# A change to a kernel

A Trainium2 kernel in raw Bass. Each change is traced through the code before it is run; then its result is given, and at the end why.

## The inputs

The reference program's inputs, by name, type and shape:

~~~text
x: float32 [16, 256, 512]
ctx_512: float32 [16, 256, 256]
fside_BxSxS_0: float32 [16, 256, 256]
L0_xattn_a_ln1_g: float32 [512]
L0_xattn_a_ln1_b: float32 [512]
L0_xattn_a_ln2_g: float32 [256]
L0_xattn_a_ln2_b: float32 [256]
L0_xattn_a_Wq: float32 [512, 512]
L0_xattn_a_bq: float32 [512]
L0_xattn_a_Wk: float32 [256, 512]
L0_xattn_a_bk: float32 [512]
L0_xattn_a_Wv: float32 [256, 512]
L0_xattn_a_bv: float32 [512]
L0_xattn_a_Wo: float32 [512, 512]
L0_xattn_a_bo: float32 [512]
L0_xattn_v_ln1_g: float32 [512]
L0_xattn_v_ln1_b: float32 [512]
L0_xattn_v_ln2_g: float32 [256]
L0_xattn_v_ln2_b: float32 [256]
L0_xattn_v_Wq: float32 [512, 512]
L0_xattn_v_bq: float32 [512]
L0_xattn_v_Wk: float32 [256, 512]
L0_xattn_v_bk: float32 [512]
L0_xattn_v_Wv: float32 [256, 512]
L0_xattn_v_bv: float32 [512]
L0_xattn_v_Wo: float32 [512, 512]
L0_xattn_v_bo: float32 [512]
L0_xattn_ln_g: float32 [512]
L0_xattn_ln_b: float32 [512]
L0_xattn_fc_W: float32 [512, 512]
L0_xattn_fc_b: float32 [512]
~~~

## The kernel

This version passes the check below. Parts that the changes do not touch are left out, as marked.

~~~python
from contextlib import ExitStack
import concourse.bass as bass
from concourse import mybir
F32 = mybir.dt.float32
F32R = mybir.dt.float32r
ALU = mybir.AluOpType
ACT = mybir.ActivationFunctionType
AX_X = mybir.AxisListType.X
P = 128
EPS = 1e-5
MODS = ("a", "v")
VECTORS = [((m, n), f"L0_xattn_{MODS[m]}_{n}") for m in (0, 1) for n in ("ln1_g", "ln2_g", "bq", "bk", "bv")]
VECTORS += [(n, f"L0_xattn_{n}") for n in ("ln_g", "ln_b")]
NORM_ROWS = ("ln1_b", "ln1_g", "ln2_b", "ln2_g")
def build(nc, a):
    B, S, D = a["x"].shape
    D2 = a["ctx_512"].shape[2]
    E = a["L0_xattn_a_Wq"].shape[1]
    DC, EC, D2C = D // P, E // P, D2 // P
    T = S // P
    TILES = 2 * T
    PAIRS = B // 2
    ROWS = TILES * P
    SCALE = float(E) ** -0.5
# ... lines 25 to 32 left out
    with ctx:
        def sb(name, shape, dt=F32, stack=ctx):
            return stack.enter_context(nc.sbuf_tensor(name, shape, dt))
        def sem(name):
            return ctx.enter_context(nc.semaphore(name))
        prod = [ctx.enter_context(nc.psum_tensor(f"prod{k}", [P, 512], F32)) for k in range(4)]
        turn = [ctx.enter_context(nc.psum_tensor(f"turn{k}", [P, 512], F32)) for k in range(4)]
        M_hi = sb("M_hi", [P, 2, DC, D2], F32R)
        M_lo = sb("M_lo", [P, 2, DC, D2], F32R)
        WA_hi = sb("WA_hi", [P, 2, D2C, D], F32R)
        WA_lo = sb("WA_lo", [P, 2, D2C, D], F32R)
        fc_hi = sb("fc_hi", [P, DC, D], F32R)
        fc_lo = sb("fc_lo", [P, DC, D], F32R)
        c_row = sb("c_row", [P, D])
        f_row = sb("f_row", [P, D])
        ident = sb("ident", [P, P])
        ones = sb("ones", [P, P])
        vec = sb("vec", [P, 48])
        cols = sb("cols", [P, 34])
        u_col = sb("u_col", [P, 2, D2C])
        w_row = sb("w_row", [P, 2, D])
        r0 = sb("r0", [P, TILES, 2])
        r0_scratch = sb("r0_scratch", [P, 2, EC])
        minus_half = sb("minus_half", [P, TILES])
        eps = sb("eps", [P, TILES])
        x_bn = sb("x_bn", [P, TILES, 6])
# ... lines 59 to 82 left out
        yn = sb("yn", [P, 2, D])
        first = ExitStack()
        WqT = [sb(f"WqT{m}", [P, EC, D], stack=first) for m in (0, 1)]
        M_scaled = sb("M_scaled", [P, 2, DC, D2], stack=first)
        bk_rep = sb("bk_rep", [P, 2, EC, P], stack=first)
        vec_rows = sb("vec_rows", [64, P], stack=first)
        norm_rows = sb("norm_rows", [P, 2, 2 * D + 2 * D2], stack=first)
        WkT_b2 = sb("WkT_b2", [P, 2, EC, D2], stack=first)
        WkT = [sb(f"WkT{m}", [P, EC, D2], stack=first) for m in (0, 1)]
        first.close()
        z2r_hi = sb("z2r_hi", [P, 2, TILES, D2], F32R)
        z2r_lo = sb("z2r_lo", [P, 2, TILES, D2], F32R)
        z1T_hi = sb("z1T_hi", [P, DC, ROWS], F32R)
# ... lines 96 to 102 left out
        b2_rows = sb("b2_rows", [P, 2, D2], stack=second)
# ... lines 104 to 108 left out
        fcW = y
        WqT_b1 = probs[:].rearrange("p b m t s -> p (b m t s)").rearrange("p (c e) -> p c e", c=EC)
# ... lines 111 to 118 left out
        def vec_cols(key):
            at, c = vec_at[key]
            return vec[:, at:at + c]
        def col(kind, m, k0=0, k1=4):
            at = (kind * 2 + m) * 4
            return cols[:, at + k0:at + k1]
        def r0_col(m):
            return cols[:, 32 + m:33 + m]
        G1S, BQ, BK, BV = range(4)
        C_STEPS, F_STEPS = 2 + 2 * EC, 1 + DC
        b1_row, g1_row = [[norm_rows[:, m, k * D:(k + 1) * D] for m in (0, 1)] for k in (0, 1)]
        b2_row, g2_row = [[norm_rows[:, m, 2 * D + k * D2:2 * D + (k + 1) * D2] for m in (0, 1)] for k in (0, 1)]
        ld = {k: sem(k + "_loaded") for k in ("vec", "WqT0", "WqT1", "WkT0", "WkT1", "WvT0", "WvT1", "Wo0", "Wo1", "b2_rows", "fc_b",
                                              "fcW", "norm_rows0", "norm_rows1", "rows")}
        zeroed = sem("zeroed")
        ident_ready = sem("ident_ready")
        ones_ready = sem("ones_ready")
        vec_turned = sem("vec_turned")
        vec_ready = sem("vec_ready")
        g1s_ready = sem("g1s_ready")
        products = sem("products")
        sums = sem("sums")
        bias_cols = sem("bias_cols")
        bk_rep_ready = sem("bk_rep_ready")
        r0_sums = sem("r0_sums")
        dots = sem("dots")
        bv_ready = sem("bv_ready")
        row_sums = sem("row_sums")
        M_scaled_done = sem("M_scaled_done")
        M_full = sem("M_full")
        M_hi_done = sem("M_hi_done")
        M_lo_done = sem("M_lo_done")
        w_full = sem("w_full")
        w_ready = sem("w_ready")
        u_full = sem("u_full")
        u_ready = sem("u_ready")
# ... lines 155 to 159 left out
        fc_hi_done = sem("fc_hi_done")
        fc_lo_done = sem("fc_lo_done")
# ... lines 162 to 177 left out
        zx_full, zx_hi, zx_lo = sem("zx_full"), sem("zx_hi"), sem("zx_lo")
# ... lines 179 to 204 left out
        def wait(eng, s, pair, per, n):
            v = pair * per + n
            if not isinstance(v, int) or v > 0:
                eng.wait_ge(s, v)
# ... lines 209 to 221 left out
        def _(sp):
            def load_x(p):
                for b in (0, 1):
                    sp.dma_start(x_in[:, b * T:(b + 1) * T, :].rearrange("p t d -> p (t d)"),
                                 x_rows[p, :, b, :]).then_inc(x_loaded, 16)
            def load_ctx(p, m):
                sp.dma_start(z2[:, m, :, :].rearrange("p (b t) d -> p b (t d)", b=2),
                             ctx_rows[m][p, :, :, :]).then_inc(ctx_loaded[m], 16)
            def load_res(p):
                for b in (0, 1):
                    sp.dma_start(x_res[:, b * T:(b + 1) * T, :].rearrange("p t d -> p (t d)"),
                                 x_rows[p, :, b, :]).then_inc(res_loaded, 16)
            def weight(dst, src, s):
                sp.dma_start(dst[:], src.rearrange("(c p) n -> p c n", p=P)).then_inc(s, 16)
            def row(dst, src, s):
                sp.dma_start(dst, src[None, :].to_broadcast([P, src.shape[0]])).then_inc(s, 16)
            sp.dma_start(vec_rows[0:NVEC, :], a["vectors"]).then_inc(ld["vec"], 16)
            for m in (0, 1):
                weight(WkT[m], a[f"WkT{m}"], ld[f"WkT{m}"])
                if m == 0:
                    weight(WqT[m], a[f"WqT{m}"], ld[f"WqT{m}"])
                row(norm_rows[:, m, :], a["norm_rows"][m, :], ld[f"norm_rows{m}"])
            weight(WqT[1], a["WqT1"], ld["WqT1"])
            load_x(0)
            for m in (0, 1):
                load_ctx(0, m)
            for m in (0, 1):
                weight(WvT[m], a[f"WvT{m}"], ld[f"WvT{m}"])
# ... lines 250 to 259 left out
            def body(i, back, front, norms):
                X, Y, Z = i, i + 1, i + 2
                if norms:
                    wait(sp, zc_full, Y, 4, 4)
                    wait(sp, z2r_lo_done, Y, 2, 2)
                    for m in (0, 1):
                        load_ctx(Z, m)
                    if not isinstance(i, int) or i + 3 < PAIRS:
                        wait(sp, z1_ready, Z, 4, 4)
                        load_x(i + 3)
                if not back:
                    sp.wait_ge(WA_full, 4)
                    load_res(0)
                if back:
                    if front:
                        wait(sp, y_ready, X, 4, 4)
                        load_res(Y)
                    for b in (0, 1):
                        wait(sp, out_ready, X, 4, (b + 1) * T)
                        sp.dma_start(out_rows[X, :, b, :],
                                     y[:, b * T:(b + 1) * T, :].rearrange("p t d -> p (t d)")).then_inc(stored[b], 16)
# ... lines 281 to 290 left out
        def _(pe):
            def mm(out, l, r, start, stop):
                return nc.tensor.matmul(out, l, r, start=start, stop=stop)
            pe.wait_ge(ld["vec"], 16)
            pe.wait_ge(ident_ready, 1)
            nc.tensor.transpose(turn[3][:, 0:NVEC], vec_rows[0:NVEC, :], ident[0:NVEC, 0:NVEC]).then_inc(vec_turned, 1)
            for m in (0, 1):
                pe.wait_ge(ld[f"WkT{m}"], 16)
                pe.wait_ge(ld[f"WqT{m}"], 16)
                for j in range(DC):
                    k = m * DC + j
                    if k >= 4:
                        pe.wait_ge(M_scaled_done, k - 3)
                    for e in range(EC):
                        last = mm(prod[k % 4][:, 0:D2], WqT[m][:, e, j * P:(j + 1) * P], WkT[m][:, e, :],
                                  e == 0, e == EC - 1)
                    last.then_inc(M_full, 1)
            pe.wait_ge(vec_ready, 1)
            for m in (0, 1):
                pe.wait_ge(bk_rep_ready, m + 1)
                for e in range(EC):
                    last = mm(turn[2 + m][:], bk_rep[:, m, e, :], WqT[m][:, e, :], e == 0, e == EC - 1)
                last.then_inc(w_full, 1)
            pe.wait_ge(M_lo_done, 2 * DC)
            pe.wait_ge(w_ready, 2)
            def key_terms():
                pe.wait_ge(ones_ready, 1)
                for m in (0, 1):
                    pe.wait_ge(bias_cols, m + 3)
                    for j in range(D2C):
                        for e in range(EC):
                            mm(prod[m][:, j:j + 1], WkT[m][:, e, j * P:(j + 1) * P], col(BQ, m, e, e + 1),
                               e == 0, e == EC - 1)
                    pe.wait_ge(r0_sums, m + 1)
                    mm(prod[m][:, 2:3], ones[:], r0_col(m), True, True).then_inc(u_full, 1)
            def output_weights():
                for m in (0, 1):
                    pe.wait_ge(ld[f"WvT{m}"], 16)
                    pe.wait_ge(ld[f"Wo{m}"], 16)
                    for j in range(D2C):
                        k = m * D2C + j
                        wait(pe, zc_lo, 0, 4, k + 1)
                        for e in range(EC):
                            last = mm(turn[k][:], WvT[m][:, e, j * P:(j + 1) * P], Wo[m][:, e, :], e == 0, e == EC - 1)
                        last.then_inc(WA_full, 1)
                wait(pe, exp_done, 0, 8, 2)
                pe.wait_ge(row_sums, F_STEPS + C_STEPS)
                mm(prod[0][:], ones[:], c_row[:], True, True).then_inc(rows_full, 1)
                wait(pe, exp_done, 0, 8, 4)
                mm(prod[1][:], ones[:], f_row[:], True, True).then_inc(rows_full, 1)
            def body(i, back, front, norms):
                X, Y = i, i + 1
                def turn_z1(k):
                    if k == 0:
                        wait(pe, z1_ready, Y, 4, 4)
                    wait(pe, pt_lo, X, 4, k + 1)
                    for n in range(TILES):
                        last = nc.tensor.transpose(turn[k][:, n * P:(n + 1) * P], z1[:, n, k * P:(k + 1) * P], ident[:])
                    last.then_inc(zx_full, 1)
                def context(k):
                    b, m = divmod(k, 2)
# ... lines 352 to 365 left out
                def project(k):
                    m, j = divmod(k, D2C)
                    if back:
                        wait(pe, c_lo, X, 4, k + 1)
                    elif k < 2:
                        pe.wait_ge(u_ready, k + 1)
                    for c in range(DC):
                        if k == 0:
                            wait(pe, zx_lo, Y, 4, c + 1)
# ... lines 375 to 413 left out
                def turn_y(n):
                    wait(pe, yn_ready, X, 4, n + 1)
                    if front:
                        wait(pe, zc_lo, Y, 4, n + 1)
                    for c in range(DC):
                        last = nc.tensor.transpose(turn[n][:, c * P:(c + 1) * P], yn[:, n % 2, c * P:(c + 1) * P], ident[:])
                    last.then_inc(yt_full, 1)
                def linear(n):
                    wait(pe, yt_lo, X, 4, n + 1)
                    if front:
                        wait(pe, exp_done, Y, 8, 2 * n + 2)
                    for c in range(DC):
                        l = (share_hi[:, n, c * P:(c + 1) * P], share_lo[:, n, c * P:(c + 1) * P])
                        for q, (ll, rr) in enumerate(passes(*l, fc_hi[:, c, :], fc_lo[:, c, :])):
                            last = mm(prod[n][:], ll, rr, c == 0 and q == 0, c == DC - 1 and q == 2)
                    last.then_inc(h_full, 1)
# ... lines 430 to 449 left out
                    for k in range(4):
                        project(k)
                        turn_z2(k)
                for n in range(4):
                    if back:
                        output(n)
                        if n >= 2:
                            turn_y(n - 2)
                for k in range(4):
                    if front:
                        scores(k)
                    if back and k < 2:
                        turn_y(k + 2)
                if not back:
                    output_weights()
                for n in range(4):
                    if back:
                        if isinstance(i, int) and (i, n) == (0, 0):
                            pe.wait_ge(fc_lo_done, DC)
                        linear(n)
                    if front and n > 0:
                        turn_probs(n - 1)
                if front:
# ... lines 473 to 475 left out
        def _(act):
            def hi(out, in_, **kw):
                return nc.scalar.activation(out, in_, ACT.Identity if "bias" in kw else ACT.Copy, **kw)
            def hi_M(m, j):
                act.wait_ge(M_scaled_done, m * DC + j + 1)
                hi(M_hi[:, m, j, :], M_scaled[:, m, j, :]).then_inc(M_hi_done, 1)
            def sum_products(kind, m, n):
                act.wait_ge(products, n)
                for e in range(EC):
                    slot = WkT_b2[:, m, e, :] if kind == BK else WqT_b1[:, e, :]
                    nc.scalar.activation(slot, slot, ACT.Copy, accum_out=col(kind, m, e, e + 1)).then_inc(sums, 1)
            def repeat_bk(m):
                act.wait_ge(ones_ready, 1)
                act.wait_ge(bias_cols, m + 1)
                for e in range(EC):
                    last = hi(bk_rep[:, m, e, :], ones[:], scale=col(BK, m, e, e + 1))
                last.then_inc(bk_rep_ready, 1)
            sum_products(BK, 0, 1)
            hi_M(0, 0)
            hi_M(0, 1)
            sum_products(BK, 1, 2)
            repeat_bk(0)
            hi_M(0, 2)
            hi_M(0, 3)
            sum_products(BQ, 0, 3)
            repeat_bk(1)
            for j in range(DC):
                hi_M(1, j)
            sum_products(BQ, 1, 4)
            def hi_fc():
                act.wait_ge(ld["fcW"], 16)
                for c in range(DC):
                    hi(fc_hi[:, c, :], fcW[:, c, :], scale=vec_cols("ln_g")[:, c:c + 1]).then_inc(fc_hi_done, 1)
            def hi_WA():
                for m in (0, 1):
# ... lines 511 to 518 left out
            def body(i, back, front, norms):
                X, Y = i, i + 1
# ... lines 521 to 590 left out
        def _(dve):
            def lo(out, in_, h):
                return nc.vector.tensor_tensor(out, in_, h.bitcast(F32), ALU.subtract)
            def lo_scaled(out, in_, s, h):
                return nc.vector.scalar_tensor_tensor(out, in_, s, h.bitcast(F32), ALU.mult, ALU.subtract)
            def x_bn_stats(p):
                wait(dve, x_loaded, p, 32, 32)
                for n in range(TILES):
                    nc.vector.bn_stats(x_bn[:, n, :], x_in[:, n, :]).then_inc(x_bn_done, 1)
            def x_bn_wait(p):
                wait(dve, x_bn_done, p, 4, 4)
            def x_bn_aggr():
                for n in range(TILES):
                    nc.vector.bn_aggr(x_mv[:, n, :], x_bn[:, n, :]).then_inc(x_stats, 1)
            def norm_x(p, n):
                wait(dve, x_rstd_done, p, 1, 1)
                nc.vector.tensor_scalar(z1[:, n, :], x_in[:, n, :], x_mv[:, n, 0:1], x_rstd[:, n:n + 1],
                                        ALU.subtract, ALU.mult).then_inc(z1_ready, 1)
            def ctx_bn_stats(p, m):
                wait(dve, ctx_loaded[m], p, 16, 16)
                for n in range(TILES):
                    nc.vector.bn_stats(ctx_bn[:, m, n, :], z2[:, m, n, :]).then_inc(ctx_bn_done, 1)
            def ctx_bn_wait(p, m):
                wait(dve, ctx_bn_done, p, 8, 4 * m + 4)
            def ctx_bn_aggr(m):
                for n in range(TILES):
                    nc.vector.bn_aggr(ctx_mv[:, m, n, :], ctx_bn[:, m, n, :]).then_inc(ctx_stats, 1)
            def norm_ctx(p, m):
                wait(dve, ctx_rstd_done, p, 2, m + 1)
                for n in range(TILES):
                    nc.vector.tensor_scalar(z2[:, m, n, :], z2[:, m, n, :], ctx_mv[:, m, n, 0:1],
                                            ctx_rstd[:, m, n:n + 1], ALU.subtract, ALU.mult).then_inc(z2_ready, 1)
            nc.vector.memset(ones[:], 1.0).then_inc(ones_ready, 1)
            dve.wait_ge(vec_turned, 1)
            nc.vector.tensor_copy(vec[:, 0:NVEC], turn[3][:, 0:NVEC]).then_inc(vec_ready, 1)
            dve.wait_ge(vec_ready, 1)
            for m in (0, 1):
                nc.vector.tensor_scalar(col(G1S, m), vec_cols((m, "ln1_g")), SCALE, None, ALU.mult).then_inc(g1s_ready, 1)
            dve.wait_ge(g1s_ready, 2)
            def lo_M(k):
                m, j = divmod(k, DC)
                dve.wait_ge(M_hi_done, k + 1)
                lo(M_lo[:, m, j, :], M_scaled[:, m, j, :], M_hi[:, m, j, :]).then_inc(M_lo_done, 1)
            for k in range(2 * DC):
                m, j = divmod(k, DC)
                dve.wait_ge(ld[f"norm_rows{m}"], 16)
                dve.wait_ge(M_full, k + 1)
                nc.vector.scalar_tensor_tensor(M_scaled[:, m, j, :], prod[k % 4][:, 0:D2], col(G1S, m, j, j + 1),
                                               g2_row[m], ALU.mult, ALU.mult).then_inc(M_scaled_done, 1)
                if k == 3:
                    x_bn_stats(0)
                    x_bn_wait(0)
                    x_bn_aggr()
                if k >= 4:
                    lo_M(k - 4)
            for n in range(TILES):
                norm_x(0, n)
            for k in range(DC, 2 * DC):
                lo_M(k)
            for m in (0, 1):
                ctx_bn_stats(0, m)
                ctx_bn_wait(0, m)
                ctx_bn_aggr(m)
            for m in (0, 1):
                dve.wait_ge(w_full, m + 1)
                nc.vector.scalar_tensor_tensor(w_row[:, m, :], turn[2 + m][:], SCALE, g1_row[m], ALU.mult,
                                               ALU.mult).then_inc(w_ready, 1)
            for m in (0, 1):
                norm_ctx(0, m)
            for m in (0, 1):
                dve.wait_ge(bias_cols, m + 3)
                nc.vector.tensor_tensor_reduce(r0_scratch[:, m, :], col(BK, m), col(BQ, m), 1.0, 0.0, ALU.mult, ALU.add,
                                               r0_col(m)).then_inc(r0_sums, 1)
            def key_terms():
                for m in (0, 1):
                    dve.wait_ge(u_full, m + 1)
                    for n in range(TILES):
                        nc.vector.tensor_scalar(r0[:, n, m:m + 1], prod[m][:, 2:3], SCALE, None, ALU.mult)
                    nc.vector.scalar_tensor_tensor(u_col[:, m, :], prod[m][:, 0:D2C], SCALE, vec_cols((m, "ln2_g")),
                                                   ALU.mult, ALU.mult).then_inc(u_ready, 1)
            row_steps = [0]
            def row_step(op, *args):
                if row_steps[0]:
                    dve.wait_ge(row_sums, row_steps[0])
                op(*args).then_inc(row_sums, 1)
                row_steps[0] += 1
# ... lines 677 to 689 left out
                    nc.vector.tensor_tensor(col(BV, m), col(BV, m), vec_cols((m, "bv")), ALU.add).then_inc(bv_ready, 1)
# ... lines 691 to 697 left out
            def output_row(k):
# ... lines 699 to 703 left out
                if half == 0:
                    dve.wait_ge(ld[f"Wo{m}"], 16)
                    dve.wait_ge(bv_ready, m + 1)
                for e in (2 * half, 2 * half + 1):
                    row_step(nc.vector.scalar_tensor_tensor, c_row[:], Wo[m][:, e, :], col(BV, m, e, e + 1),
                             c_row[:], ALU.mult, ALU.add)
            def lo_fc():
                for c in range(DC):
                    dve.wait_ge(fc_hi_done, c + 1)
                    lo_scaled(fc_lo[:, c, :], fcW[:, c, :], vec_cols("ln_g")[:, c:c + 1], fc_hi[:, c, :]).then_inc(fc_lo_done, 1)
            def output_weights():
                for m in (0, 1):
                    for j in range(D2C):
                        k = m * D2C + j
                        dve.wait_ge(WA_hi_done, k + 1)
                        lo_scaled(WA_lo[:, m, j, :], turn[k][:], vec_cols((m, "ln2_g"))[:, j:j + 1],
                                  WA_hi[:, m, j, :]).then_inc(WA_lo_done, 1)
            def body(i, back, front, norms):
                X, Y, Z = i, i + 1, i + 2
                for k in range(4):
                    if front:
                        wait(dve, zx_hi, Y, 4, k + 1)
                        lo(z1T_lo[:, k, :], turn[k][:], z1T_hi[:, k, :]).then_inc(zx_lo, 1)
                    if back:
                        b, m = divmod(k, 2)
                        wait(dve, c_hi, X, 4, k + 1)
                        lo(cT_lo[:, b, m, :, :].rearrange("p j s -> p (j s)"), prod[k][:],
                           cT_hi[:, b, m, :, :].rearrange("p j s -> p (j s)")).then_inc(c_lo, 1)
                if not back:
                    key_terms()
                if norms:
                    x_bn_stats(Z)
                if front:
                    for k in range(4):
# ... lines 738 to 746 left out
                        wait(dve, zc_hi, Y, 4, k + 1)
                        lo(z2T_lo[:, m, j, :], turn[k][:], z2T_hi[:, m, j, :]).then_inc(zc_lo, 1)
                        if not back:
                            value_bias(k)
                            linear_row(k)
                if isinstance(i, int) and i == 0:
                    lo_fc()
                    dve.wait_ge(fc_lo_done, DC)
                def norm_x_tiles(n0, n1):
                    wait(dve, r_product, Y, 8, 8)
# ... lines 757 to 816 left out
                    output_row(3)
                    output_weights()
                for n in range(4):
                    if norms and n < 2:
                        ctx_bn_stats(Z, n)
                        ctx_bn_wait(Z, n)
                    if front and back and n < 2:
                        invert(n + 2)
                    if back:
                        wait(dve, h_full, X, 4, n + 1)
                        wait(dve, yf_ready, X, 4, n + 1)
                        nc.vector.tensor_tensor(y[:, n, :], prod[n][:], y[:, n, :], ALU.add).then_inc(out_ready, 1)
                    if norms:
                        if n < 2:
                            ctx_bn_aggr(n)
                        else:
                            norm_ctx(Z, n - 2)
                    if front and n > 0:
                        wait(dve, pt_hi, Y, 4, n)
                        lo(share_lo[:, n - 1, :], turn[n - 1][:], share_hi[:, n - 1, :]).then_inc(pt_lo, 1)
                if front:
                    wait(dve, pt_hi, Y, 4, 4)
# ... lines 839 to 841 left out
        def _(pool):
# ... lines 843 to 854 left out
            def rstd_x(p):
                rstd(x_ve[:], x_rstd[:], x_mv[:, :, 1], TILES, x_stats, (p, 4, 4), x_ve_done, (p, 1, 1), x_rstd_done)
            def rstd_ctx(p, m):
                rstd(ctx_ve[:, m, :], ctx_rstd[:, m, :], ctx_mv[:, m, :, 1], TILES, ctx_stats, (p, 8, 4 * m + 4),
                     ctx_ve_done, (p, 2, m + 1), ctx_rstd_done)
            def product(kind, m):
                pool.wait_ge(ld[f"norm_rows{m}"], 16)
                if kind == BK:
                    pool.wait_ge(ld[f"WkT{m}"], 16)
                    out, weight, row = WkT_b2[:, m, :, :], WkT[m][:], b2_row[m]
                else:
                    pool.wait_ge(ld[f"WqT{m}"], 16)
                    if m:
                        pool.wait_ge(sums, 3 * EC)
                    out, weight, row = WqT_b1, WqT[m][:], b1_row[m]
                nc.gpsimd.tensor_tensor(out, weight, row[:, None, :].to_broadcast(list(weight.shape)),
                                        ALU.mult).then_inc(products, 1)
            def bias_column(kind, m, name, n):
                pool.wait_ge(sums, (n + 1) * EC)
                nc.gpsimd.tensor_tensor(col(kind, m), col(kind, m), vec_cols((m, name)), ALU.add).then_inc(bias_cols, 1)
            pool.wait_ge(vec_ready, 1)
            product(BK, 0)
            product(BK, 1)
            bias_column(BK, 0, "bk", 0)
            product(BQ, 0)
            bias_column(BK, 1, "bk", 1)
            rstd_x(0)
            product(BQ, 1)
            bias_column(BQ, 0, "bq", 2)
            rstd_ctx(0, 0)
            rstd_ctx(0, 1)
            bias_column(BQ, 1, "bq", 3)
            pool.wait_ge(w_ready, 2)
            def body(i, back, front, norms):
                X, Y, Z = i, i + 1, i + 2
                if front:
                    wait(pool, z1_ready, Y, 4, 4)
                    for k in range(2 * TILES):
                        n, m = divmod(k, 2)
                        if k < 4:
                            wait(pool, pt_full, X, 4, k + 1)
                        else:
                            wait(pool, r_summed, Y, 8, k - 3)
                        nc.gpsimd.tensor_tensor(probs[:, k % 4 // 2, k % 2, :, :].rearrange("p t s -> p (t s)"),
                                                z1[:, n, :], w_row[:, m, :], ALU.mult).then_inc(r_product, 1)
                if back:
                    wait(pool, res_loaded, X, 32, 32)
                    if isinstance(i, int) and i == 0:
                        pool.wait_ge(rows_ready, 1)
                    for n in range(TILES):
                        nc.gpsimd.tensor_tensor(x_res[:, n, :], x_res[:, n, :], c_row[:], ALU.add).then_inc(res_ready, 1)
                if norms:
                    rstd_x(Z)
# ... lines 908 to 918 left out
                if front:
                    wait(pool, r_summed, Y, 8, 8)
                    if not back:
                        pool.wait_ge(u_ready, 2)
                    nc.gpsimd.tensor_tensor(r_sb[:], r_sum[:], r0[:], ALU.add).then_inc(r_ready, 1)
                    wait(pool, r_ready, Y, 1, 1)
                    for k in range(4):
                        b, m = divmod(k, 2)
                        wait(pool, max_ready, Y, 4, k + 1)
                        r = r_sb[:, b * T:(b + 1) * T, m]
                        nc.gpsimd.tensor_tensor(neg_top[:, b, m, :], neg_max[:, b, m, :], r, ALU.subtract).then_inc(top_ready, 1)
# ... lines 930 to 941 left out
def kernel(**inputs):
# ... lines 943 to 947 left out
    laid = dict(inputs)
    for m, mode in enumerate(MODS):
        for w in ("Wq", "Wk", "Wv"):
            laid[f"{w}T{m}"] = _np.asarray(inputs[f"L0_xattn_{mode}_{w}"]).T
    laid["vectors"] = _np.concatenate([_np.asarray(inputs[n]).reshape(-1, P) for _, n in VECTORS])
    laid["norm_rows"] = _np.stack([_np.concatenate([_np.asarray(inputs[f"L0_xattn_{mode}_{n}"]) for n in NORM_ROWS])
                                   for mode in MODS])
    arrays, aps = {}, {}
    for name, value in laid.items():
        v = _np.ascontiguousarray(value)
        arrays[f"in_{name}_dram"] = v
        aps[name] = nc.dram_tensor(f"in_{name}_dram", v.shape, _mybir.dt.from_np(v.dtype), kind="ExternalInput").ap()
    aps["out"] = nc.dram_tensor("out_0_dram", inputs["x"].shape, _mybir.dt.float32, kind="ExternalOutput").ap()
# ... lines 961 to 964 left out
~~~

## The check

Each version is built for the chip and then run in the instruction-level simulator with its race detector on. The run must end, and the outputs must be finite and agree with the reference within bounds. A version can fail by a data race, a semaphore race, a deadlock, NaN or inf, wrong values, a read of memory that it has not written, or a refusal by the build. The simulator fills memory that was never written with NaN and refuses most reads of bytes that still belong to an earlier tile. The race detector takes semaphore waits and drains, with what follows from them, as order. Queue order serves between TensorE's matmuls and transposes, except in the row-tile case below; on another engine it does not order a compute instruction's write after an earlier compute instruction's read, whatever the distance. It also counts as data races, when nothing orders them, two engines on one PSUM bank and 32-partition quadrant, reads included; two matmuls from different row tiles of one tiling mode into one bank and quadrant; and two Pool instructions in which different Q7 cores both read or both write the same 16 partitions, the cores being counted from each operand's start partition. A wait on an engine's compute instruction covers its earlier compute instructions. Most reads of SBUF or PSUM bytes last written under another tensor's name are refused, padding included.

## Change 1, to the kernel above

~~~diff
--- before.py
+++ after.py
@@ -9,9 +9,8 @@
 P = 128
 EPS = 1e-5
 MODS = ("a", "v")
-VECTORS = [((m, n), f"L0_xattn_{MODS[m]}_{n}") for m in (0, 1) for n in ("ln1_g", "ln2_g", "bq", "bk", "bv")]
+VECTORS = [((m, n), f"L0_xattn_{MODS[m]}_{n}") for m in (0, 1) for n in ("ln1_g", "ln2_g", "ln2_b", "bq", "bk", "bv")]
 VECTORS += [(n, f"L0_xattn_{n}") for n in ("ln_g", "ln_b")]
-NORM_ROWS = ("ln1_b", "ln1_g", "ln2_b", "ln2_g")
 def build(nc, a):
     B, S, D = a["x"].shape
     D2 = a["ctx_512"].shape[2]
@@ -48,11 +47,11 @@
         ident = sb("ident", [P, P])
         ones = sb("ones", [P, P])
         vec = sb("vec", [P, 48])
-        cols = sb("cols", [P, 34])
+        cols = sb("cols", [P, 36])
         u_col = sb("u_col", [P, 2, D2C])
         w_row = sb("w_row", [P, 2, D])
         r0 = sb("r0", [P, TILES, 2])
-        r0_scratch = sb("r0_scratch", [P, 2, EC])
+        r0_scratch = sb("r0_scratch", [P, 2, D2C + EC])
         minus_half = sb("minus_half", [P, TILES])
         eps = sb("eps", [P, TILES])
         x_bn = sb("x_bn", [P, TILES, 6])
@@ -83,12 +82,12 @@
         yn = sb("yn", [P, 2, D])
         first = ExitStack()
         WqT = [sb(f"WqT{m}", [P, EC, D], stack=first) for m in (0, 1)]
+        w_diag = sb("w_diag", [P, 2, DC, P], stack=first)
+        vec_rows = sb("vec_rows", [64, P], stack=first)
+        w_scratch = sb("w_scratch", [P, D2 + 1], stack=first)
+        norm_rows = sb("norm_rows", [P, 2, 2 * D + 2 * D2 + 1], stack=first)
         M_scaled = sb("M_scaled", [P, 2, DC, D2], stack=first)
-        bk_rep = sb("bk_rep", [P, 2, EC, P], stack=first)
-        vec_rows = sb("vec_rows", [64, P], stack=first)
-        norm_rows = sb("norm_rows", [P, 2, 2 * D + 2 * D2], stack=first)
-        WkT_b2 = sb("WkT_b2", [P, 2, EC, D2], stack=first)
-        WkT = [sb(f"WkT{m}", [P, EC, D2], stack=first) for m in (0, 1)]
+        WkT = [sb(f"WkT{m}", [P, EC, D2 + 1], stack=first) for m in (0, 1)]
         first.close()
         z2r_hi = sb("z2r_hi", [P, 2, TILES, D2], F32R)
         z2r_lo = sb("z2r_lo", [P, 2, TILES, D2], F32R)
@@ -122,14 +121,17 @@
         def col(kind, m, k0=0, k1=4):
             at = (kind * 2 + m) * 4
             return cols[:, at + k0:at + k1]
-        def r0_col(m):
-            return cols[:, 32 + m:33 + m]
-        G1S, BQ, BK, BV = range(4)
+        r0_cols = cols[:, 32:34]
+        u_b2 = cols[:, 34:36]
+        G1S, BQ, W, BV = range(4)
         C_STEPS, F_STEPS = 2 + 2 * EC, 1 + DC
         b1_row, g1_row = [[norm_rows[:, m, k * D:(k + 1) * D] for m in (0, 1)] for k in (0, 1)]
-        b2_row, g2_row = [[norm_rows[:, m, 2 * D + k * D2:2 * D + (k + 1) * D2] for m in (0, 1)] for k in (0, 1)]
-        ld = {k: sem(k + "_loaded") for k in ("vec", "WqT0", "WqT1", "WkT0", "WkT1", "WvT0", "WvT1", "Wo0", "Wo1", "b2_rows", "fc_b",
+        g2_row = [norm_rows[:, m, 2 * D:2 * D + D2] for m in (0, 1)]
+        b2_one_row = [norm_rows[:, m, 2 * D + D2:2 * D + 2 * D2 + 1] for m in (0, 1)]
+        ld = {k: sem(k + "_loaded") for k in ("vec", "WqT1", "WkT0", "WkT1", "WvT0", "WvT1", "Wo0", "Wo1", "b2_rows", "fc_b",
                                               "fcW", "norm_rows0", "norm_rows1", "rows")}
+        ld["WqT0"] = [sem("WqT0_left_loaded"), sem("WqT0_right_loaded")]
+        ld["WqT1"] = [ld["WqT1"]]
         zeroed = sem("zeroed")
         ident_ready = sem("ident_ready")
         ones_ready = sem("ones_ready")
@@ -138,9 +140,12 @@
         g1s_ready = sem("g1s_ready")
         products = sem("products")
         sums = sem("sums")
-        bias_cols = sem("bias_cols")
-        bk_rep_ready = sem("bk_rep_ready")
-        r0_sums = sem("r0_sums")
+        bq_cols = sem("bq_cols")
+        w_dots = sem("w_dots")
+        diag_ready = sem("diag_ready")
+        r0_parts = sem("r0_parts")
+        r0_full = sem("r0_full")
+        r0_ready = sem("r0_ready")
         dots = sem("dots")
         bv_ready = sem("bv_ready")
         row_sums = sem("row_sums")
@@ -236,13 +241,16 @@
             def row(dst, src, s):
                 sp.dma_start(dst, src[None, :].to_broadcast([P, src.shape[0]])).then_inc(s, 16)
             sp.dma_start(vec_rows[0:NVEC, :], a["vectors"]).then_inc(ld["vec"], 16)
-            for m in (0, 1):
-                weight(WkT[m], a[f"WkT{m}"], ld[f"WkT{m}"])
-                if m == 0:
-                    weight(WqT[m], a[f"WqT{m}"], ld[f"WqT{m}"])
-                row(norm_rows[:, m, :], a["norm_rows"][m, :], ld[f"norm_rows{m}"])
-            weight(WqT[1], a["WqT1"], ld["WqT1"])
+            weight(WkT[0], a["WkT0"], ld["WkT0"])
+            for h in (0, 1):
+                cols_h = slice(h * D // 2, (h + 1) * D // 2)
+                sp.dma_start(WqT[0][:, :, cols_h],
+                             a["WqT0"].rearrange("(c p) n -> p c n", p=P)[:, :, cols_h]).then_inc(ld["WqT0"][h], 16)
+            row(norm_rows[:, 0, :], a["norm_rows"][0, :], ld["norm_rows0"])
+            weight(WkT[1], a["WkT1"], ld["WkT1"])
             load_x(0)
+            weight(WqT[1], a["WqT1"], ld["WqT1"][0])
+            row(norm_rows[:, 1, :], a["norm_rows"][1, :], ld["norm_rows1"])
             for m in (0, 1):
                 load_ctx(0, m)
             for m in (0, 1):
@@ -296,33 +304,37 @@
             nc.tensor.transpose(turn[3][:, 0:NVEC], vec_rows[0:NVEC, :], ident[0:NVEC, 0:NVEC]).then_inc(vec_turned, 1)
             for m in (0, 1):
                 pe.wait_ge(ld[f"WkT{m}"], 16)
-                pe.wait_ge(ld[f"WqT{m}"], 16)
                 for j in range(DC):
                     k = m * DC + j
+                    if j % 2 == 0 and j // 2 < len(ld[f"WqT{m}"]):
+                        pe.wait_ge(ld[f"WqT{m}"][j // 2], 16)
                     if k >= 4:
                         pe.wait_ge(M_scaled_done, k - 3)
+                        pe.wait_ge(w_dots, k - 3)
                     for e in range(EC):
-                        last = mm(prod[k % 4][:, 0:D2], WqT[m][:, e, j * P:(j + 1) * P], WkT[m][:, e, :],
+                        last = mm(prod[k % 4][:, 0:D2 + 1], WqT[m][:, e, j * P:(j + 1) * P], WkT[m][:, e, :],
                                   e == 0, e == EC - 1)
                     last.then_inc(M_full, 1)
             pe.wait_ge(vec_ready, 1)
+            pe.wait_ge(ones_ready, 1)
             for m in (0, 1):
-                pe.wait_ge(bk_rep_ready, m + 1)
-                for e in range(EC):
-                    last = mm(turn[2 + m][:], bk_rep[:, m, e, :], WqT[m][:, e, :], e == 0, e == EC - 1)
+                pe.wait_ge(diag_ready, m + 1)
+                for j in range(DC):
+                    last = mm(turn[2 + m][:, j * P:(j + 1) * P], ones[:], w_diag[:, m, j, :], True, True)
                 last.then_inc(w_full, 1)
-            pe.wait_ge(M_lo_done, 2 * DC)
-            pe.wait_ge(w_ready, 2)
             def key_terms():
-                pe.wait_ge(ones_ready, 1)
+                pe.wait_ge(M_scaled_done, 2 * DC)
+                pe.wait_ge(w_dots, 2 * DC)
                 for m in (0, 1):
-                    pe.wait_ge(bias_cols, m + 3)
+                    pe.wait_ge(bq_cols, m + 1)
                     for j in range(D2C):
                         for e in range(EC):
-                            mm(prod[m][:, j:j + 1], WkT[m][:, e, j * P:(j + 1) * P], col(BQ, m, e, e + 1),
-                               e == 0, e == EC - 1)
-                    pe.wait_ge(r0_sums, m + 1)
-                    mm(prod[m][:, 2:3], ones[:], r0_col(m), True, True).then_inc(u_full, 1)
+                            last = mm(prod[2 + m][:, j:j + 1], WkT[m][:, e, j * P:(j + 1) * P], col(BQ, m, e, e + 1),
+                                      e == 0, e == EC - 1)
+                    last.then_inc(u_full, 1)
+            def row_terms():
+                pe.wait_ge(r0_parts, 6)
+                mm(prod[3][:, D2C:D2C + 2], ones[:], r0_cols, True, True).then_inc(r0_full, 1)
             def output_weights():
                 for m in (0, 1):
                     pe.wait_ge(ld[f"WvT{m}"], 16)
@@ -343,6 +355,8 @@
                 def turn_z1(k):
                     if k == 0:
                         wait(pe, z1_ready, Y, 4, 4)
+                    if not back and k >= 2:
+                        pe.wait_ge(w_ready, k - 1)
                     wait(pe, pt_lo, X, 4, k + 1)
                     for n in range(TILES):
                         last = nc.tensor.transpose(turn[k][:, n * P:(n + 1) * P], z1[:, n, k * P:(k + 1) * P], ident[:])
@@ -368,7 +382,10 @@
                     if back:
                         wait(pe, c_lo, X, 4, k + 1)
                     elif k < 2:
-                        pe.wait_ge(u_ready, k + 1)
+                        pe.wait_ge(M_lo_done, 2 * DC)
+                    else:
+                        pe.wait_ge(u_ready, 2)
+                        pe.wait_ge(r0_ready, 1)
                     for c in range(DC):
                         if k == 0:
                             wait(pe, zx_lo, Y, 4, c + 1)
@@ -450,23 +467,28 @@
                     for k in range(4):
                         project(k)
                         turn_z2(k)
+                        if not back and k == 0:
+                            row_terms()
                 for n in range(4):
                     if back:
                         output(n)
                         if n >= 2:
                             turn_y(n - 2)
+                if not front:
+                    linear(0)
                 for k in range(4):
                     if front:
                         scores(k)
-                    if back and k < 2:
-                        turn_y(k + 2)
+                    if back and k in (1, 2):
+                        turn_y(k + 1)
                 if not back:
                     output_weights()
                 for n in range(4):
                     if back:
                         if isinstance(i, int) and (i, n) == (0, 0):
                             pe.wait_ge(fc_lo_done, DC)
-                        linear(n)
+                        if front or n > 0:
+                            linear(n)
                     if front and n > 0:
                         turn_probs(n - 1)
                 if front:
@@ -479,29 +501,27 @@
             def hi_M(m, j):
                 act.wait_ge(M_scaled_done, m * DC + j + 1)
                 hi(M_hi[:, m, j, :], M_scaled[:, m, j, :]).then_inc(M_hi_done, 1)
-            def sum_products(kind, m, n):
-                act.wait_ge(products, n)
+            def sum_products(m):
+                act.wait_ge(products, m + 1)
                 for e in range(EC):
-                    slot = WkT_b2[:, m, e, :] if kind == BK else WqT_b1[:, e, :]
-                    nc.scalar.activation(slot, slot, ACT.Copy, accum_out=col(kind, m, e, e + 1)).then_inc(sums, 1)
-            def repeat_bk(m):
-                act.wait_ge(ones_ready, 1)
-                act.wait_ge(bias_cols, m + 1)
-                for e in range(EC):
-                    last = hi(bk_rep[:, m, e, :], ones[:], scale=col(BK, m, e, e + 1))
-                last.then_inc(bk_rep_ready, 1)
-            sum_products(BK, 0, 1)
+                    nc.scalar.activation(WqT_b1[:, e, :], WqT_b1[:, e, :], ACT.Copy,
+                                         accum_out=col(BQ, m, e, e + 1)).then_inc(sums, 1)
+            def diagonals(m):
+                for j in range(DC):
+                    act.wait_ge(w_dots, m * DC + j + 1)
+                    last = hi(w_diag[:, m, j, :], ident[:], scale=col(W, m, j, j + 1))
+                last.then_inc(diag_ready, 1)
+            act.wait_ge(ident_ready, 1)
             hi_M(0, 0)
             hi_M(0, 1)
-            sum_products(BK, 1, 2)
-            repeat_bk(0)
+            sum_products(0)
             hi_M(0, 2)
             hi_M(0, 3)
-            sum_products(BQ, 0, 3)
-            repeat_bk(1)
+            diagonals(0)
             for j in range(DC):
                 hi_M(1, j)
-            sum_products(BQ, 1, 4)
+            diagonals(1)
+            sum_products(1)
             def hi_fc():
                 act.wait_ge(ld["fcW"], 16)
                 for c in range(DC):
@@ -627,47 +647,53 @@
             for m in (0, 1):
                 nc.vector.tensor_scalar(col(G1S, m), vec_cols((m, "ln1_g")), SCALE, None, ALU.mult).then_inc(g1s_ready, 1)
             dve.wait_ge(g1s_ready, 2)
-            def lo_M(k):
-                m, j = divmod(k, DC)
-                dve.wait_ge(M_hi_done, k + 1)
-                lo(M_lo[:, m, j, :], M_scaled[:, m, j, :], M_hi[:, m, j, :]).then_inc(M_lo_done, 1)
+            def lo_M(j):
+                dve.wait_ge(M_hi_done, DC + j + 1)
+                lo(M_lo[:, 1, j, :], M_scaled[:, 1, j, :], M_hi[:, 1, j, :]).then_inc(M_lo_done, 1)
             for k in range(2 * DC):
                 m, j = divmod(k, DC)
                 dve.wait_ge(ld[f"norm_rows{m}"], 16)
                 dve.wait_ge(M_full, k + 1)
                 nc.vector.scalar_tensor_tensor(M_scaled[:, m, j, :], prod[k % 4][:, 0:D2], col(G1S, m, j, j + 1),
                                                g2_row[m], ALU.mult, ALU.mult).then_inc(M_scaled_done, 1)
+                if k > 0:
+                    dve.wait_ge(w_dots, k)
+                nc.vector.tensor_tensor_reduce(w_scratch[:], prod[k % 4][:, 0:D2 + 1], b2_one_row[m], 1.0, 0.0, ALU.mult,
+                                               ALU.add, col(W, m, j, j + 1)).then_inc(w_dots, 1)
                 if k == 3:
                     x_bn_stats(0)
                     x_bn_wait(0)
                     x_bn_aggr()
-                if k >= 4:
-                    lo_M(k - 4)
-            for n in range(TILES):
-                norm_x(0, n)
-            for k in range(DC, 2 * DC):
-                lo_M(k)
-            for m in (0, 1):
-                ctx_bn_stats(0, m)
-                ctx_bn_wait(0, m)
-                ctx_bn_aggr(m)
+                if k >= 6:
+                    for n in (2 * (k - 6), 2 * (k - 6) + 1):
+                        norm_x(0, n)
+            ctx_bn_stats(0, 0)
+            ctx_bn_wait(0, 0)
+            ctx_bn_aggr(0)
             for m in (0, 1):
                 dve.wait_ge(w_full, m + 1)
                 nc.vector.scalar_tensor_tensor(w_row[:, m, :], turn[2 + m][:], SCALE, g1_row[m], ALU.mult,
                                                ALU.mult).then_inc(w_ready, 1)
-            for m in (0, 1):
-                norm_ctx(0, m)
-            for m in (0, 1):
-                dve.wait_ge(bias_cols, m + 3)
-                nc.vector.tensor_tensor_reduce(r0_scratch[:, m, :], col(BK, m), col(BQ, m), 1.0, 0.0, ALU.mult, ALU.add,
-                                               r0_col(m)).then_inc(r0_sums, 1)
+            for j in range(DC):
+                lo_M(j)
+            dve.wait_ge(w_ready, 2)
+            dve.wait_ge(M_lo_done, 2 * DC)
             def key_terms():
                 for m in (0, 1):
                     dve.wait_ge(u_full, m + 1)
-                    for n in range(TILES):
-                        nc.vector.tensor_scalar(r0[:, n, m:m + 1], prod[m][:, 2:3], SCALE, None, ALU.mult)
-                    nc.vector.scalar_tensor_tensor(u_col[:, m, :], prod[m][:, 0:D2C], SCALE, vec_cols((m, "ln2_g")),
+                    nc.vector.scalar_tensor_tensor(u_col[:, m, :], prod[2 + m][:, 0:D2C], SCALE, vec_cols((m, "ln2_g")),
                                                    ALU.mult, ALU.mult).then_inc(u_ready, 1)
+                    nc.vector.tensor_tensor_reduce(r0_scratch[:, m, 0:D2C], prod[2 + m][:, 0:D2C], vec_cols((m, "ln2_b")),
+                                                   1.0, 0.0, ALU.mult, ALU.add, u_b2[:, m:m + 1]).then_inc(r0_parts, 1)
+                    nc.vector.tensor_tensor_reduce(r0_scratch[:, m, D2C:D2C + EC], col(BQ, m), vec_cols((m, "bk")),
+                                                   1.0, 0.0, ALU.mult, ALU.add, r0_cols[:, m:m + 1]).then_inc(r0_parts, 1)
+                dve.wait_ge(r0_parts, 4)
+                nc.vector.tensor_tensor(r0_cols, r0_cols, u_b2, ALU.add).then_inc(r0_parts, 2)
+            def row_terms():
+                dve.wait_ge(r0_full, 1)
+                for n in range(TILES):
+                    last = nc.vector.tensor_scalar(r0[:, n, :], prod[3][:, D2C:D2C + 2], SCALE, None, ALU.mult)
+                last.then_inc(r0_ready, 1)
             row_steps = [0]
             def row_step(op, *args):
                 if row_steps[0]:
@@ -707,10 +733,9 @@
                 for e in (2 * half, 2 * half + 1):
                     row_step(nc.vector.scalar_tensor_tensor, c_row[:], Wo[m][:, e, :], col(BV, m, e, e + 1),
                              c_row[:], ALU.mult, ALU.add)
-            def lo_fc():
-                for c in range(DC):
-                    dve.wait_ge(fc_hi_done, c + 1)
-                    lo_scaled(fc_lo[:, c, :], fcW[:, c, :], vec_cols("ln_g")[:, c:c + 1], fc_hi[:, c, :]).then_inc(fc_lo_done, 1)
+            def lo_fc(c):
+                dve.wait_ge(fc_hi_done, c + 1)
+                lo_scaled(fc_lo[:, c, :], fcW[:, c, :], vec_cols("ln_g")[:, c:c + 1], fc_hi[:, c, :]).then_inc(fc_lo_done, 1)
             def output_weights():
                 for m in (0, 1):
                     for j in range(D2C):
@@ -718,6 +743,10 @@
                         dve.wait_ge(WA_hi_done, k + 1)
                         lo_scaled(WA_lo[:, m, j, :], turn[k][:], vec_cols((m, "ln2_g"))[:, j:j + 1],
                                   WA_hi[:, m, j, :]).then_inc(WA_lo_done, 1)
+                        if k in (1, 2):
+                            ctx_bn_stats(1, k - 1)
+                            ctx_bn_wait(1, k - 1)
+                            ctx_bn_aggr(k - 1)
             def body(i, back, front, norms):
                 X, Y, Z = i, i + 1, i + 2
                 for k in range(4):
@@ -731,6 +760,12 @@
                            cT_hi[:, b, m, :, :].rearrange("p j s -> p (j s)")).then_inc(c_lo, 1)
                 if not back:
                     key_terms()
+                    norm_ctx(0, 0)
+                    ctx_bn_stats(0, 1)
+                    ctx_bn_wait(0, 1)
+                    ctx_bn_aggr(1)
+                    row_terms()
+                    norm_ctx(0, 1)
                 if norms:
                     x_bn_stats(Z)
                 if front:
@@ -749,8 +784,9 @@
                         if not back:
                             value_bias(k)
                             linear_row(k)
+                        if isinstance(i, int) and i == 0:
+                            lo_fc(k)
                 if isinstance(i, int) and i == 0:
-                    lo_fc()
                     dve.wait_ge(fc_lo_done, DC)
                 def norm_x_tiles(n0, n1):
                     wait(dve, r_product, Y, 8, 8)
@@ -817,7 +853,7 @@
                     output_row(3)
                     output_weights()
                 for n in range(4):
-                    if norms and n < 2:
+                    if norms and back and n < 2:
                         ctx_bn_stats(Z, n)
                         ctx_bn_wait(Z, n)
                     if front and back and n < 2:
@@ -827,10 +863,10 @@
                         wait(dve, yf_ready, X, 4, n + 1)
                         nc.vector.tensor_tensor(y[:, n, :], prod[n][:], y[:, n, :], ALU.add).then_inc(out_ready, 1)
                     if norms:
-                        if n < 2:
+                        if n >= 2:
+                            norm_ctx(Z, n - 2)
+                        elif back:
                             ctx_bn_aggr(n)
-                        else:
-                            norm_ctx(Z, n - 2)
                     if front and n > 0:
                         wait(dve, pt_hi, Y, 4, n)
                         lo(share_lo[:, n - 1, :], turn[n - 1][:], share_hi[:, n - 1, :]).then_inc(pt_lo, 1)
@@ -857,33 +893,30 @@
             def rstd_ctx(p, m):
                 rstd(ctx_ve[:, m, :], ctx_rstd[:, m, :], ctx_mv[:, m, :, 1], TILES, ctx_stats, (p, 8, 4 * m + 4),
                      ctx_ve_done, (p, 2, m + 1), ctx_rstd_done)
-            def product(kind, m):
+            def product(m):
                 pool.wait_ge(ld[f"norm_rows{m}"], 16)
-                if kind == BK:
-                    pool.wait_ge(ld[f"WkT{m}"], 16)
-                    out, weight, row = WkT_b2[:, m, :, :], WkT[m][:], b2_row[m]
-                else:
-                    pool.wait_ge(ld[f"WqT{m}"], 16)
-                    if m:
-                        pool.wait_ge(sums, 3 * EC)
-                    out, weight, row = WqT_b1, WqT[m][:], b1_row[m]
-                nc.gpsimd.tensor_tensor(out, weight, row[:, None, :].to_broadcast(list(weight.shape)),
+                for loaded in ld[f"WqT{m}"]:
+                    pool.wait_ge(loaded, 16)
+                if m:
+                    pool.wait_ge(sums, EC)
+                nc.gpsimd.tensor_tensor(WqT_b1, WqT[m][:], b1_row[m][:, None, :].to_broadcast([P, EC, D]),
                                         ALU.mult).then_inc(products, 1)
-            def bias_column(kind, m, name, n):
-                pool.wait_ge(sums, (n + 1) * EC)
-                nc.gpsimd.tensor_tensor(col(kind, m), col(kind, m), vec_cols((m, name)), ALU.add).then_inc(bias_cols, 1)
+            def bq_column(m):
+                pool.wait_ge(sums, (m + 1) * EC)
+                nc.gpsimd.tensor_tensor(col(BQ, m), col(BQ, m), vec_cols((m, "bq")), ALU.add).then_inc(bq_cols, 1)
+            def lo_M(j):
+                pool.wait_ge(M_hi_done, j + 1)
+                nc.gpsimd.tensor_tensor(M_lo[:, 0, j, :], M_scaled[:, 0, j, :], M_hi[:, 0, j, :].bitcast(F32),
+                                        ALU.subtract).then_inc(M_lo_done, 1)
             pool.wait_ge(vec_ready, 1)
-            product(BK, 0)
-            product(BK, 1)
-            bias_column(BK, 0, "bk", 0)
-            product(BQ, 0)
-            bias_column(BK, 1, "bk", 1)
+            product(0)
+            for j in range(DC):
+                lo_M(j)
+            bq_column(0)
             rstd_x(0)
-            product(BQ, 1)
-            bias_column(BQ, 0, "bq", 2)
+            product(1)
             rstd_ctx(0, 0)
-            rstd_ctx(0, 1)
-            bias_column(BQ, 1, "bq", 3)
+            bq_column(1)
             pool.wait_ge(w_ready, 2)
             def body(i, back, front, norms):
                 X, Y, Z = i, i + 1, i + 2
@@ -897,6 +930,8 @@
                             wait(pool, r_summed, Y, 8, k - 3)
                         nc.gpsimd.tensor_tensor(probs[:, k % 4 // 2, k % 2, :, :].rearrange("p t s -> p (t s)"),
                                                 z1[:, n, :], w_row[:, m, :], ALU.mult).then_inc(r_product, 1)
+                        if not back and k == 3:
+                            rstd_ctx(0, 1)
                 if back:
                     wait(pool, res_loaded, X, 32, 32)
                     if isinstance(i, int) and i == 0:
@@ -919,7 +954,7 @@
                 if front:
                     wait(pool, r_summed, Y, 8, 8)
                     if not back:
-                        pool.wait_ge(u_ready, 2)
+                        pool.wait_ge(r0_ready, 1)
                     nc.gpsimd.tensor_tensor(r_sb[:], r_sum[:], r0[:], ALU.add).then_inc(r_ready, 1)
                     wait(pool, r_ready, Y, 1, 1)
                     for k in range(4):
@@ -949,9 +984,11 @@
     for m, mode in enumerate(MODS):
         for w in ("Wq", "Wk", "Wv"):
             laid[f"{w}T{m}"] = _np.asarray(inputs[f"L0_xattn_{mode}_{w}"]).T
+        laid[f"WkT{m}"] = _np.concatenate([laid[f"WkT{m}"], _np.asarray(inputs[f"L0_xattn_{mode}_bk"])[:, None]], axis=1)
     laid["vectors"] = _np.concatenate([_np.asarray(inputs[n]).reshape(-1, P) for _, n in VECTORS])
-    laid["norm_rows"] = _np.stack([_np.concatenate([_np.asarray(inputs[f"L0_xattn_{mode}_{n}"]) for n in NORM_ROWS])
-                                   for mode in MODS])
+    laid["norm_rows"] = _np.stack([_np.concatenate(
+        [_np.asarray(inputs[f"L0_xattn_{mode}_{n}"]) for n in ("ln1_b", "ln1_g", "ln2_g", "ln2_b")]
+        + [_np.ones(1, _np.float32)]) for mode in MODS])
     arrays, aps = {}, {}
     for name, value in laid.items():
         v = _np.ascontiguousarray(value)
~~~

### Trace

1. Hunks in order.
- VECTORS gains ln2_b; NORM_ROWS is dropped.
- cols grows 34→36 and r0_scratch to 6 columns per m.
- The `first` stack is reordered: WqT, w_diag, vec_rows, w_scratch, norm_rows (+1), M_scaled, WkT (+1). bk_rep and WkT_b2 go.
- Kind BK becomes W; views r0_cols, u_b2 and b2_one_row are new. WqT0 gets two load semaphores; bq_cols, w_dots, diag_ready, r0_parts, r0_full and r0_ready are new.
- SP: WqT0 is loaded in halves; the order changes.
- PE: M products are 257 wide, w comes from ones × w_diag, key_terms uses prod[2+m], row_terms uses prod[3][:,2:4]; waits in turn_z1 and project change; linear(0) and turn_y move.
- ACT: sum_products only for BQ; diagonals are added.
- DVE: w_dots reductions, half of lo_M, new key_terms and row_terms, context norms and lo_fc move.
- Pool: product(m), lo_M for m=0, bq_column, rstd_ctx(0,1) inside the body.
- Host: bk is appended to WkT, and norm_rows is reordered with a trailing 1.

2. Shapes. `at = (kind * 2 + m) * 4` and the four turn banks fit D=E=512, D2=256, DC=EC=4, D2C=2. Vectors per m take 4+2+2+4+4+4=20 columns, two modes 40, ln_g and ln_b 8: NVEC=48, exactly `vec [P, 48]`, under the 64 rows of vec_rows. BV ends at column 32; r0_cols is 32:34 and u_b2 34:36. Fits.

3. Host layout. The norm row is b1(512), g1(512), g2(256), b2(256), 1 = 1537. g2_row is 1024:1280 and b2_one_row 1280:1537, matching. WkT is [E,257] and fills [P,4,257]. The output prod[:,0:257] is 1028 bytes, inside a bank.

4. Values. Column 256 of the product is Wq·bk, so the dot with [b2,1] is Wq(Wk·b2+bk), the old w. ones × diag(W_j) copies W_j along all partitions. r0 was bq'·(bk+Wk·b2); now it is bq'·bk plus (WkTᵀbq')·b2, summed over partitions by ones, and scaled in row_terms. Same quantity.

5. M loop. For m=0, j=0 waits the left half, j=2 the right (columns 256:512); for m=1, only j=0 waits. At k=4 PE waits M_scaled_done 1 and w_dots 1, so both DVE reads of prod[0] have ended; at k=7, both counts are 4. w_scratch is rewritten after `dve.wait_ge(w_dots, k)`. Each reduce has one PSUM input. The last w_dots (8) is waited by ACT in diagonals(1).

6. Startup order. Pool lo_M(0..3) needs M_hi_done 4; ACT reaches it after products 1 and DVE's k=3. bq_column(0) needs sums 4; rstd_x(0) needs the x statistics from k=3. DVE norm_x at k=6 waits rstd_x, which needs nothing later than k=3. product(1) waits sums 4, so WqT_b1 is free. ACT's sum_products(1) waits products 2 after diagonals(1), which needs only w_dots 8. No cycle. M_lo_done has two incrementers, but every printed wait on it asks the total 8.

7. Does the body overwrite `first` too early? Offsets: WqT 0–16384, w_diag to 20480, vec_rows to 20992, w_scratch to about 22020, norm_rows to about 34.3 K, M_scaled to about 42.5 K, then WkT. z2r_hi and z2r_lo cover WqT; z1T_hi is 16384–24576. z1T_hi[0] and [1] fall on w_diag; ACT writes after zx_full, which covers PE's earlier diagonal matmuls. z1T_hi[2] meets w_scratch and b1_row; `pe.wait_ge(w_ready, k - 1)` gives 1. z1T_hi[3] meets g1_row of m=0, read before w_ready 1; PE waits 2. Pool's product(1) reads WqT1 and b1_row of m=1; ACT waited products 2 before any zx_hi. Closed for these. The tensors of lines 96 to 108 have no printed placement beyond b2_rows.

8. PSUM turn. w uses turn[2], turn[3]; turn_z1(2) waits w_ready 1 and turn_z1(3) waits 2, so DVE's reads precede. turn[3]'s vec read is closed by vec_ready.

9. PSUM prod. key_terms waits M_scaled_done 8 and w_dots 8 before prod[2]. Does row_terms hit DVE's reads of prod[3]? It waits r0_parts 6: four reductions give 4, DVE waits 4, the add gives +2. The last count follows every read. project(2) and (3) wait r0_ready 1, which covers all four row_terms copies and the earlier reduce of prod[2]. start=True on columns 2:4 clears bits, not data.

10. `.then_inc(r0_parts, 2)` is a compute increment of 2. The Trainium skill's overview says compute semaphores increment by 1. Whether the builder refuses 2 is not printed; the count itself works out. It remains a risk.

11. u_col. project(0) and (1) formerly waited u_ready; now they wait only M_lo_done. A reader of u_col downstream of project(0) that relied on PE would now race DVE's key_terms. The reader sits in left-out lines, and whether it waits u_ready itself is unseen, so no fault follows from printed lines. project(2) and (3) wait u_ready 2.

12. Waits in body(-1). DVE: zx_lo 4, key_terms (needs bq_cols 2, issued before Pool's body), norm_ctx(0,0) (rstd_ctx(0,0), also before the body), ctx statistics 1, row_terms. PE reaches row_terms after project(0) and turn_z2(0); m=0's context is normalised by then. turn_z2's wait is left out. Pool's rstd_ctx(0,1) after k=3 needs ctx_stats 8, which DVE gives after key_terms; four products need no r_summed. ACT's order between zx_hi and the r sums is left out.

13. norm_ctx(0,1) waits ctx_rstd_done 2. Pair 1's ctx_bn_stats moves into output_weights at k=1,2: waits are 12 and 16 on ctx_bn_done, after 8 from pair 0. The later branch is guarded by `back`, so nothing is counted twice. SP's load of pair 1 waits zc_full and z2r_lo_done of pair 0; the lo writes for z2r are unseen.

14. lo_fc(k) inside the loop waits fc_hi_done k+1; hi_fc's call place is left out. In the last body linear(0) waits yt_lo 1, which follows turn_y(0), already issued; turn_y(2) and (3) still come before linear(1).

15. Pool lo_M reads two SBUF operands and writes SBUF; no PSUM is involved. M_scaled is ordered through M_hi_done. r0 goes to Pool by r0_ready. Semaphores rise by 4 net.

16. Weighing: no printed line gives a certain fault. The riskiest new access is PE's row_terms write and DVE's reads in prod[3], closed by `pe.wait_ge(r0_parts, 6)` and `pe.wait_ge(r0_ready, 1)`. Leftover risks, in order: a race on u_col, a cycle through unseen waits, the increment by 2. The forecast is a pass with moderate confidence.

Verdict before the run: it passes the check (chance of passing: 63 in 100).

### Result

The version passed the check.

## Why change 1 passed

A near version failed with a data race:

~~~text
RaceCondition: Single-core race (core 0)
WRITE(z1T_hi) without proper synchronization with prior op READ(M_scaled) which is DVE instruction #51, but this WRITE is only synchronized with DVE instructions through #49.
Prior Instruction I-2401 : DVE TensorTensor wait:S[M_hi_done]>=5 out=[dt.float32r@M_lo_set+1024:[[2048, 128], [1, 256]]] in=[dt.float32@M_scaled_set+1024:[[2048, 128], [1, 256]], dt.float32@M_hi_set+1024:[[2048, 128], [1, 256]]] op=AluOpType.subtract  update:S[M_lo_done]++1
[cut]
~~~

From that version to this one:

~~~diff
--- before.py
+++ after.py
@@ -83,10 +83,9 @@
         first = ExitStack()
         WqT = [sb(f"WqT{m}", [P, EC, D], stack=first) for m in (0, 1)]
-        M_scaled = sb("M_scaled", [P, 2, DC, D2], stack=first)
         w_diag = sb("w_diag", [P, 2, DC, P], stack=first)
         vec_rows = sb("vec_rows", [64, P], stack=first)
         w_scratch = sb("w_scratch", [P, D2 + 1], stack=first)
         norm_rows = sb("norm_rows", [P, 2, 2 * D + 2 * D2 + 1], stack=first)
-        gap = sb("gap", [P, 1024], stack=first)
+        M_scaled = sb("M_scaled", [P, 2, DC, D2], stack=first)
         WkT = [sb(f"WkT{m}", [P, EC, D2 + 1], stack=first) for m in (0, 1)]
         first.close()
@@ -678,4 +677,6 @@
             for j in range(DC):
                 lo_M(j)
+            dve.wait_ge(w_ready, 2)
+            dve.wait_ge(M_lo_done, 2 * DC)
             def key_terms():
                 for m in (0, 1):
@@ -921,6 +922,4 @@
                 X, Y, Z = i, i + 1, i + 2
                 if front:
-                    if not back:
-                        rstd_ctx(0, 1)
                     wait(pool, z1_ready, Y, 4, 4)
                     for k in range(2 * TILES):
@@ -932,4 +931,6 @@
                         nc.gpsimd.tensor_tensor(probs[:, k % 4 // 2, k % 2, :, :].rearrange("p t s -> p (t s)"),
                                                 z1[:, n, :], w_row[:, m, :], ALU.mult).then_inc(r_product, 1)
+                        if not back and k == 3:
+                            rstd_ctx(0, 1)
                 if back:
                     wait(pool, res_loaded, X, 32, 32)
~~~

The weak place is SBUF reuse after `first.close()`. `z2r_hi` and `z2r_lo` take 8192 bytes each per partition, so `z1T_hi` covers 16384 to 24576, right behind the `WqT` bytes.

In the near version `M_scaled` stood directly after `WqT`, on those same bytes. The message names the DVE read at `M_scaled_set+1024` with `M_hi_done]>=5`. That is `lo_M(0)` for m=1, at bytes 20480 to 21504. The third 2048-byte slice of `z1T_hi` starts at 20480. The latest printed DVE order before it is `pe.wait_ge(w_ready, k - 1)`, value 1 at k=2. That covers the first `w_row` write (likely #49), while `lo_M(0)` is issued after both.

This version places `M_scaled` after `norm_rows`, at about 34.3 K to 42.5 K, clear of `z1T_hi`. What lies under `z1T_hi` now is `w_diag`, `vec_rows`, `w_scratch` and the start of `norm_rows`. Its DVE users finish by `w_ready` 1.

Likely, the added `dve.wait_ge(w_ready, 2)` and `dve.wait_ge(M_lo_done, 2 * DC)` order DVE's own later writes over `norm_rows` and `M_scaled`. The check's rule says queue order on DVE does not order a write after an earlier read. Each wait's removal alone was not run.

The trace in hindsight. Step 7 decided it: it laid out `first` in bytes, put `M_scaled` at about 34.3 K to 42.5 K, and closed the `z1T_hi` slices with `w_ready` 1 and 2. The sizes alone add up to 34316 and 42508.

The gap is that the trace left open which later tensors cover `M_scaled`, and never said what the two waits after `lo_M` order. Step 16 named `prod[3]` as riskiest, not this overlap.

Steps 11, 12, 13 and 14 rested partly on left-out lines, and step 7 left lines 96 to 108 open. The pass settles, for the checker, the doubts on `u_col`, a cycle and the increment by 2. It settles nothing about that increment on the chip.

To carry over. When tensors in a closed and reused SBUF region are reordered, recompute each offset in bytes, and for each later tensor on top check that a wait or an explicit drain orders its writer after the last read and the last write there, on its own engine too.
